# A change to a kernel

A Trainium2 kernel in raw Bass. Each change is traced through the code before it is run; then its result is given, and at the end why.

## The kernel

This version passes the check below.

~~~python
import concourse.bass as bass
from concourse import mybir
from contextlib import ExitStack
P = 128
def rectangles(n):
    room = -(-n * (n - 1) // 2 // P) * P
    for rows in range(n, 0, -1):
        found, j1, at = [], n, 0
        while j1 > 1:
            for r in range(min(rows, j1 - 1), 0, -1):
                rest = (j1 - r) * (j1 - r - 1) // 2
                left, step = j1 - r - 1, max(r - 1, 1)
                least = (left // step) * step * (step - 1) // 2
                if at + r * (j1 - 1) + rest + least <= room:
                    break
            found.append((j1 - r, j1, at))
            at += r * (j1 - 1)
            j1 -= r
        if at <= room:
            return found, room
    raise ValueError(n)
def dlrm_tower(nc, cold_ids, hot_ids, dense, cold, hot, w_dense, w_pairs, b1, w2, b2, w3, out):
    fp32, fp32r, int32 = mybir.dt.float32, mybir.dt.float32r, mybir.dt.int32
    ACT, ALU = mybir.ActivationFunctionType, mybir.AluOpType
    D, B = dense.shape
    HOT = len(hot)
    NC = 1 + len(cold)
    N = NC + HOT
    H1, H2 = w2.shape[1] * P, w2.shape[2]
    M1 = H1 // P
    SIDES = 2
    SB = SIDES * P
    STEPS = B // SB
    RECTANGLES, PLACES = rectangles(N)
    C = PLACES // P
    S = 32
    Q = 4
    GROUPS = [range(q, min(q + Q, len(cold))) for q in range(0, len(cold), Q)]
    NG = len(GROUPS)
    CH = [t.shape[0] // P for t in hot]
    assert all(t.shape[0] % P == 0 for t in hot)
    LOTS, h = [], 0
    while h < HOT:
        n = 2 if h + 1 < HOT and CH[h + 1] == CH[h] else 1
        LOTS.append(range(h, h + n))
        h += n
    NL = len(LOTS)
    PIECES = []
    for lot, tables in enumerate(LOTS):
        ch = CH[tables[0]]
        for chunks in (range(0, ch // 2), range(ch // 2, ch)) if len(tables) > 1 else (range(ch),):
            PIECES.append((lot, chunks))
    NP = len(PIECES)
    LAST_PIECE = [max(n for n, (of, _) in enumerate(PIECES) if of == lot) for lot in range(NL)]
    RING = 3
    PIECE = max(len(chunks) * len(LOTS[lot]) for lot, chunks in PIECES) * SB
    NT = 3
    VISITS = [("hot", 0, 0), ("cold", 0, 0), ("hot", 0, 1), ("cold", 0, 1), ("hot", 0, 2), ("cold", 0, 2),
              ("hot", 0, 3), ("cold", 0, 3), ("cold", 0, 4), ("cold", 1, 0), ("hot", 0, 4), ("cold", 1, 1),
              ("cold", 1, 2), ("cold", 1, 3), ("cold", 1, 4)]
    assert len(VISITS) == SIDES * NG + NL
    BANK = [n % NT for n in range(len(VISITS))]
    PER_STEP = [BANK.count(k) for k in range(NT)]
    COLD_PER_STEP = [sum(BANK[n] == k for n, v in enumerate(VISITS) if v[0] == "cold") for k in range(NT)]
    def visits(i):
        return VISITS
    def visit(i, what, side, q):
        n = visits(i).index((what, side, q))
        k = BANK[n]
        return k, i * PER_STEP[k] + BANK[:n].count(k)
    def cold_filled(i, side, q):
        order = visits(i)
        n = order.index(("cold", side, q))
        k = BANK[n]
        return k, i * COLD_PER_STEP[k] + sum(BANK[m] == k for m in range(n + 1) if order[m][0] == "cold")
    ctx = ExitStack()
    with ctx:
        def sb(name, shape, dt=fp32):
            return ctx.enter_context(nc.sbuf_tensor(name, shape, dt))
        def pb(name, shape):
            return ctx.enter_context(nc.psum_tensor(name, shape, fp32))
        def sem(name):
            return ctx.enter_context(nc.semaphore(name))
        idx = sb("idx", [P, STEPS * SIDES, NC - 1], int32)
        rows = [sb(f"rows{s}", [P, NC - 1, D]) for s in range(SIDES)]
        dense_in = sb("dense_in", [P, SB])
        featT = [sb(f"featT{s}", [P, P * N + S]) for s in range(SIDES)]
        pairs = [sb(f"pairs{s}", [P, PLACES]) for s in range(SIDES)]
        denseT = sb("denseT", [P, SB])
        ident = sb("ident", [P, P])
        sizes = sorted(set(CH))
        row_no_int = sb("row_no_int", [P, sum(sizes)], int32)
        ids_wide = sb("ids_wide", [P, HOT, SB], int32)
        onehot = [sb(f"onehot{o}", [P, PIECE], fp32r) for o in range(RING)]
        table = [[sb(f"table{h}_{x}", [P, CH[h], D], fp32r) for x in ("high", "low")] for h in range(HOT)]
        wd = sb("wd", [P, H1])
        wp = sb("wp", [P, C, H1])
        w2s = sb("w2s", [P, M1, H2])
        w3s = sb("w3s", [P, H2])
        b1s = sb("b1s", [P, M1])
        b2s = sb("b2s", [P, H2])
        y_col = sb("y_col", [P, STEPS, SIDES])
        RAW_PLACES = 5
        RAW = max(max(CH) * D, H1)
        sizes_of = {"hid1": M1 * SB, "weighed": SIDES * H2, "pairsT": C * SB, "square": (N - 1) * S}
        arena = sb("arena", [P, max(RAW_PLACES * RAW, sum(sizes_of.values()))])
        raw = [arena[:, k * RAW:(k + 1) * RAW] for k in range(RAW_PLACES)]
        view, at = {}, 0
        for name, size in sizes_of.items():
            view[name] = arena[:, at:at + size]
            at += size
        hid1 = view["hid1"].rearrange("p (m b) -> p m b", b=SB)
        weighed = view["weighed"].rearrange("p (s h) -> p s h", h=H2)
        pairsT = view["pairsT"].rearrange("p (c b) -> p c b", b=SB)
        square = view["square"].rearrange("p (j i) -> p j i", i=S)
        bankT = [pb(f"bankT{k}", [P, 512]) for k in range(NT)]
        gram = pb("gram", [P, S, S])
        bankH = [pb(f"bankH{k}", [P, 512]) for k in range(2)]
        row_no_bank = pb("row_no", [P, sum(sizes), 1])
        row_no = row_no_bank[:, :, :]
        idx_loaded = sem("idx_loaded")
        ids_loaded = [sem(f"ids_loaded{lot}") for lot in range(NL)]
        dense_loaded = sem("dense_loaded")
        rows_loaded = [[sem(f"rows_loaded{s}_{q}") for q in range(NG)] for s in range(SIDES)]
        small_loaded = sem("small_loaded")
        raw_loaded = [sem(f"raw_loaded{k}") for k in range(RAW_PLACES)]
        high_ready = sem("high_ready")
        split_ready = sem("split_ready")
        wd_ready = sem("wd_ready")
        ident_zero = sem("ident_zero")
        ident_ready = sem("ident_ready")
        row_no_counted = sem("row_no_counted")
        row_no_ready = sem("row_no_ready")
        slack_ready = sem("slack_ready")
        bankT_full = [sem(f"bankT_full{k}") for k in range(NT)]
        bankT_free = [sem(f"bankT_free{k}") for k in range(NT)]
        onehot_ready = sem("onehot_ready")
        onehot_used = sem("onehot_used")
        denseT_ready = sem("denseT_ready")
        gram_full = sem("gram_full")
        square_ready = sem("square_ready")
        pairs_ready = sem("pairs_ready")
        pairsT_full = sem("pairsT_full")
        pairsT_ready = sem("pairsT_ready")
        hid1_full = sem("hid1_full")
        hid1_ready = sem("hid1_ready")
        hid2_full = sem("hid2_full")
        last_hid1_full = sem("last_hid1_full")
        last_hid1_ready = sem("last_hid1_ready")
        last_hid2_full = sem("last_hid2_full")
        biased = sem("biased")
        y_ready = sem("y_ready")
        y_stored = [sem(f"y_stored{k}") for k in range(2)]
        SMALL = 6
        block = ctx.enter_context(nc.Block())
        def by_sample(side):
            return featT[side][:, 0:P * N].rearrange("p (b n) -> p b n", n=N)
        def row_no_of(h, chunks):
            k = sum(size for size in sizes if size < CH[h])
            return row_no[:, k + chunks[0]:k + chunks[-1] + 1, :]
        def hidden1_at(m):
            return bankH[m // 2][:, (m % 2) * SB:(m % 2 + 1) * SB]
        def last_hidden1_at(side, m):
            if side == 0:
                return bankH[m % 2][:, m // 2 * P:(m // 2 + 1) * P]
            g = m % 2 * (S // 2) + m // 2 * (P // S)
            return gram[:, g:g + P // S, :].rearrange("p g j -> p (g j)")
        def hidden2_at(side):
            return bankH[0][:, side * H2:(side + 1) * H2]
        def wait(eng, semaphore, value):
            if not isinstance(value, int) or value > 0:
                eng.wait_ge(semaphore, value)
        @block.sync
        def _(sp):
            def load_raw(n):
                k = n % RAW_PLACES
                wait(sp, split_ready, n - RAW_PLACES + 1)
                sp.dma_start(raw[k][:, 0:CH[n] * D], hot[n].rearrange("(p c) d -> p (c d)", p=P))\
                  .then_inc(raw_loaded[k], 16)
            def load_dense(i):
                wait(sp, denseT_ready, i)
                sp.dma_start(dense_in[:, :], dense[:, i * SB:(i + 1) * SB]).then_inc(dense_loaded, 16)
            def load_ids(i, lot):
                wait(sp, onehot_ready, (i - 1) * NP + LAST_PIECE[lot] + 1 if i else 0)
                h0, h1 = LOTS[lot][0], LOTS[lot][-1] + 1
                sp.dma_start(ids_wide[:, h0:h1, :].rearrange("p h b -> p (h b)"),
                             hot_ids[i:i + 1, h0 * SB:h1 * SB].partition_broadcast(P)).then_inc(ids_loaded[lot], 16)
            def store(i):
                sp.wait_ge(y_ready, i + 2)
                sp.dma_start(out[i, :, :], y_col[:, i, :])\
                  .then_inc(y_stored[i % 2], 16)
            sp.dma_start(idx[:, :, :].rearrange("p t f -> p (t f)"), cold_ids).then_inc(idx_loaded, 16)
            load_ids(0, 0)
            load_raw(0)
            load_raw(1)
            load_ids(0, 1)
            load_raw(2)
            load_raw(3)
            load_dense(0)
            load_raw(4)
            for lot in range(2, NL):
                load_ids(0, lot)
            for n in range(RAW_PLACES, HOT):
                load_raw(n)
            sp.dma_start(wd[:, :], w_dense[:, 0, :]).then_inc(small_loaded, 16)
            wait(sp, split_ready, HOT - RAW_PLACES + 1)
            sp.dma_start(raw[HOT % RAW_PLACES][:, 0:H1], w_dense[:, 1, :]).then_inc(raw_loaded[HOT % RAW_PLACES], 16)
            for dst, src in ((wp[:, :, :], w_pairs), (w2s[:, :, :], w2), (w3s[:, :], w3), (b1s[:, :], b1), (b2s[:, :], b2)):
                sp.dma_start(dst, src).then_inc(small_loaded, 16)
            for i in range(1, STEPS):
                for lot in range(NL):
                    load_ids(i, lot)
                load_dense(i)
                if i > 1:
                    store(i - 2)
            store(STEPS - 2)
            store(STEPS - 1)
            for k in range(2):
                sp.wait_ge(y_stored[k], STEPS // 2 * 16)
        @block.gpsimd
        def _(pool):
            nc.gpsimd.memset(ident[:, :], 0.0).then_inc(ident_zero, 1)
            at = 0
            for size in sizes:
                nc.gpsimd.iota(row_no_int[:, at:at + size], [[1, size]], base=0, channel_multiplier=size)\
                  .then_inc(row_no_counted, 1)
                at += size
            pool.wait_ge(ident_zero, 1)
            nc.gpsimd.affine_select(out=ident[:, :], in_=ident[:, :], compare_op=ALU.not_equal, fill=1.0,
                                    base=0, pattern=[[-1, P]], channel_multiplier=1).then_inc(ident_ready, 1)
            pool.wait_ge(idx_loaded, 16)
            for i in range(STEPS):
                for side in range(SIDES):
                    for q, group in enumerate(GROUPS):
                        if i:
                            k, count = cold_filled(i - 1, side, q)
                            pool.wait_ge(bankT_full[k], count)
                        for slot in group:
                            nc.gpsimd.indirect_dma_start(
                                rows[side][:, slot, :], None, cold[slot][:, :],
                                bass.IndirectOffsetOnAxis(ap=idx[:, i * SIDES + side, slot:slot + 1], axis=0),
                            ).then_inc(rows_loaded[side][q], 16)
        @block.tensor
        def _(pe):
            def hot_piece(i, n):
                lot, chunks = PIECES[n]
                k, count = visit(i, "hot", 0, lot)
                begun = n > 0 and PIECES[n - 1][0] == lot
                if not begun:
                    wait(pe, bankT_free[k], count)
                pe.wait_ge(onehot_ready, i * NP + (n + 1))
                for t, h in enumerate(LOTS[lot]):
                    if isinstance(i, int) and i == 0:
                        pe.wait_ge(split_ready, h + 1)
                    o = bankT[k][:, t * SB:(t + 1) * SB]
                    for m, c in enumerate(chunks):
                        at = (m * len(LOTS[lot]) + t) * SB
                        for x in range(2):
                            last = nc.tensor.matmul(o, table[h][x][:, c, :], onehot[n % RING][:, at:at + SB],
                                                    start=not begun, stop=c == CH[h] - 1 and x == 1,
                                                    skip_group_check=True)
                            begun = True
                last.then_inc(onehot_used, 1)
            def hot_lot(i, lot):
                for n in range(NP):
                    if PIECES[n][0] == lot:
                        hot_piece(i, n)
            def transpose_group(i, side, q):
                k, before = visit(i, "cold", side, q)
                pe.wait_ge(rows_loaded[side][q], i * (16 * len(GROUPS[q])) + 16 * len(GROUPS[q]))
                wait(pe, bankT_free[k], before)
                for n, slot in enumerate(GROUPS[q]):
                    last = nc.tensor.transpose(bankT[k][:, n * P:(n + 1) * P], rows[side][:, slot, :], ident[:, :])
                last.then_inc(bankT_full[k], 1)
            def products(i, side, half):
                if half == 0:
                    upto = visits(i).index(("hot", 0, NL - 1) if side == 0 else ("cold", 1, NG - 1))
                    for k in range(NT):
                        pe.wait_ge(bankT_free[k], i * PER_STEP[k] + BANK[:upto + 1].count(k))
                    wait(pe, square_ready, i * SIDES + side)
                x = featT[side]
                for g in range(half * S // 2, (half + 1) * S // 2):
                    for a in range(P // S):
                        at = (a * S + g) * N
                        last = nc.tensor.matmul(gram[a * S:(a + 1) * S, g, 0:N - 1], x[:, at:at + S],
                                                x[:, at + 1:at + N], start=True, stop=True)
                if half == 1:
                    last.then_inc(gram_full, 1)
            def transpose_pairs(i, side):
                pe.wait_ge(pairs_ready, i * SIDES + (side + 1))
                if side == 0:
                    pe.wait_ge(y_ready, i + 1)
                for c in range(C):
                    last = nc.tensor.transpose(bankH[side][:, c * P:(c + 1) * P], pairs[side][:, c * P:(c + 1) * P],
                                               ident[:, :])
                last.then_inc(pairsT_full, 1)
            def layer1(i, m):
                if m == 0:
                    pe.wait_ge(pairsT_ready, i * SIDES + SIDES)
                    pe.wait_ge(denseT_ready, i + 1)
                o, w = hidden1_at(m), slice(m * P, (m + 1) * P)
                nc.tensor.matmul(o, wd[:, w], denseT[:, :], start=True, stop=False)
                for c in range(C):
                    last = nc.tensor.matmul(o, wp[:, c, w], pairsT[:, c, :], start=False, stop=c == C - 1)
                if m % 2:
                    last.then_inc(hid1_full, 1)
            def layer2(i, side, terms):
                for c in terms:
                    if side == 0 and c % 2 == 0:
                        pe.wait_ge(hid1_ready, i * 2 + (c // 2 + 1))
                    last = nc.tensor.matmul(hidden2_at(side), hid1[:, c, side * P:(side + 1) * P], w2s[:, c, :],
                                            start=c == 0, stop=c == M1 - 1)
                if M1 - 1 in terms:
                    last.then_inc(hid2_full, 1)
            def last_pairs(i, side):
                pe.wait_ge(bankT_free[side], (i + 1) * PER_STEP[side])
                pe.wait_ge(pairs_ready, i * SIDES + (side + 1))
                for c in range(C):
                    last = nc.tensor.transpose(bankT[side][:, c * P:(c + 1) * P],
                                               pairs[side][:, c * P:(c + 1) * P], ident[:, :])
                last.then_inc(pairsT_full, 1)
            def last_layer1(i, side):
                if side == 0:
                    pe.wait_ge(denseT_ready, i + 1)
                    pe.wait_ge(y_ready, i + 1)
                pe.wait_ge(pairsT_ready, i * SIDES + (side + 1))
                b = slice(side * P, (side + 1) * P)
                for m in range(M1):
                    if m > 1:
                        pe.wait_ge(last_hid1_ready, side * M1 + (m - 1))
                    o, w = last_hidden1_at(side, m), slice(m * P, (m + 1) * P)
                    nc.tensor.matmul(o, wd[:, w], denseT[:, b], start=True, stop=False)
                    for c in range(C):
                        last = nc.tensor.matmul(o, wp[:, c, w], pairsT[:, c, b], start=False, stop=c == C - 1)
                    last.then_inc(last_hid1_full, 1)
            def last_layer2(side):
                for c in range(M1):
                    pe.wait_ge(last_hid1_ready, side * M1 + (c + 1))
                    last = nc.tensor.matmul(bankT[2 - 2 * side][:, 0:H2], hid1[:, c, side * P:(side + 1) * P],
                                            w2s[:, c, :], start=c == 0, stop=c == M1 - 1)
                last.then_inc(last_hid2_full, 1)
            def step(i, first=False):
                b = i - 1
                hot_piece(i, 0)
                if not first:
                    products(b, 1, 0)
                hot_piece(i, 1)
                if not first:
                    products(b, 1, 1)
                transpose_group(i, 0, 0)
                hot_lot(i, 1)
                transpose_group(i, 0, 1)
                hot_lot(i, 2)
                if not first:
                    transpose_pairs(b, 0)
                transpose_group(i, 0, 2)
                if not first:
                    transpose_pairs(b, 1)
                hot_lot(i, 3)
                if not first:
                    layer1(b, 0)
                    layer1(b, 1)
                transpose_group(i, 0, 3)
                if not first:
                    layer1(b, 2)
                    layer1(b, 3)
                transpose_group(i, 0, 4)
                transpose_group(i, 1, 0)
                hot_lot(i, 4)
                transpose_group(i, 1, 1)
                if not first:
                    layer2(b, 0, range(M1 // 2))
                products(i, 0, 0)
                if not first:
                    layer2(b, 0, range(M1 // 2, M1))
                transpose_group(i, 1, 2)
                if not first:
                    layer2(b, 1, range(M1 // 2))
                products(i, 0, 1)
                if not first:
                    layer2(b, 1, range(M1 // 2, M1))
                transpose_group(i, 1, 3)
                transpose_group(i, 1, 4)
            for side in range(SIDES):
                pe.wait_ge(slack_ready, side + 1)
            pe.wait_ge(ident_ready, 1)
            step(0, first=True)
            pe.wait_ge(small_loaded, SMALL * 16)
            pe.wait_ge(wd_ready, 1)
            with pe.Fori(1, STEPS) as i:
                step(i)
            last = STEPS - 1
            last_pairs(last, 0)
            products(last, 1, 0)
            products(last, 1, 1)
            last_layer1(last, 0)
            last_pairs(last, 1)
            last_layer2(0)
            last_layer1(last, 1)
            last_layer2(1)
        @block.scalar
        def _(act):
            def high(n):
                k = n % RAW_PLACES
                act.wait_ge(raw_loaded[k], (n // RAW_PLACES + 1) * 16)
                nc.scalar.copy(table[n][0][:, :, :].rearrange("p c d -> p (c d)"), raw[k][:, 0:CH[n] * D])\
                  .then_inc(high_ready, 1)
            def copy_cold(i, side, q):
                k, count = cold_filled(i, side, q)
                act.wait_ge(bankT_full[k], count)
                group = GROUPS[q]
                nc.scalar.copy(by_sample(side)[:, :, 1 + group[0]:1 + group[-1] + 1].rearrange("p b n -> p n b"),
                               bankT[k][:, 0:len(group) * P].rearrange("p (n b) -> p n b", b=P)).then_inc(bankT_free[k], 1)
            def copy_hot(i, lot):
                k, _ = visit(i, "hot", 0, lot)
                if i and lot == 0:
                    act.wait_ge(gram_full, i * SIDES)
                act.wait_ge(onehot_used, i * NP + LAST_PIECE[lot] + 1)
                group, first = LOTS[lot], NC + LOTS[lot][0]
                src = bankT[k][:, 0:len(group) * SB].rearrange("p (n s b) -> p n s b", s=SIDES, b=P)
                for side in range(SIDES):
                    last = nc.scalar.copy(by_sample(side)[:, :, first:first + len(group)].rearrange("p b n -> p n b"),
                                          src[:, :, side, :])
                last.then_inc(bankT_free[k], 1)
            def place_dense(i):
                act.wait_ge(dense_loaded, i * 16 + 16)
                for side in range(SIDES):
                    nc.scalar.copy(by_sample(side)[:, :, 0], dense_in[:, side * P:(side + 1) * P])
            def copy_dense(i):
                nc.scalar.copy(denseT[:, :], dense_in[:, :]).then_inc(denseT_ready, 1)
            def copy_pairs(i, side):
                act.wait_ge(pairsT_full, i * SIDES + (side + 1))
                bank = bankT[side] if i == STEPS - 1 else bankH[side]
                nc.scalar.copy(pairsT[:, :, side * P:(side + 1) * P],
                               bank[:, 0:C * P].rearrange("p (c b) -> p c b", b=P)).then_inc(pairsT_ready, 1)
            def hidden1(i, half):
                act.wait_ge(hid1_full, i * 2 + (half + 1))
                for m in (2 * half, 2 * half + 1):
                    last = nc.scalar.activation(hid1[:, m, :], hidden1_at(m), ACT.Relu, bias=b1s[:, m:m + 1])
                last.then_inc(hid1_ready, 1)
            def last_hidden1(side):
                for m in range(M1):
                    act.wait_ge(last_hid1_full, side * M1 + (m + 1))
                    nc.scalar.activation(hid1[:, m, side * P:(side + 1) * P], last_hidden1_at(side, m), ACT.Relu,
                                         bias=b1s[:, m:m + 1]).then_inc(last_hid1_ready, 1)
            def step(i):
                b = i - 1
                copy_hot(i, 0)
                copy_cold(i, 0, 0)
                copy_hot(i, 1)
                copy_cold(i, 0, 1)
                copy_hot(i, 2)
                copy_pairs(b, 0)
                copy_cold(i, 0, 2)
                copy_pairs(b, 1)
                copy_hot(i, 3)
                place_dense(i)
                hidden1(b, 0)
                copy_cold(i, 0, 3)
                hidden1(b, 1)
                copy_dense(i)
                copy_cold(i, 0, 4)
                copy_cold(i, 1, 0)
                copy_hot(i, 4)
                copy_cold(i, 1, 1)
                copy_cold(i, 1, 2)
                copy_cold(i, 1, 3)
                copy_cold(i, 1, 4)
            for h in range(5):
                high(h)
            copy_hot(0, 0)
            copy_cold(0, 0, 0)
            place_dense(0)
            high(5)
            copy_hot(0, 1)
            copy_cold(0, 0, 1)
            for h in (6, 7, 8):
                high(h)
            copy_hot(0, 2)
            copy_cold(0, 0, 2)
            copy_hot(0, 3)
            copy_cold(0, 0, 3)
            copy_cold(0, 0, 4)
            copy_cold(0, 1, 0)
            copy_hot(0, 4)
            copy_cold(0, 1, 1)
            copy_cold(0, 1, 2)
            copy_cold(0, 1, 3)
            copy_cold(0, 1, 4)
            copy_dense(0)
            act.wait_ge(small_loaded, SMALL * 16)
            act.wait_ge(split_ready, HOT)
            act.wait_ge(wd_ready, 1)
            for i in range(1, STEPS):
                step(i)
            last = STEPS - 1
            copy_pairs(last, 0)
            last_hidden1(0)
            copy_pairs(last, 1)
            last_hidden1(1)
        @block.vector
        def _(dve):
            def low(n):
                k = n % RAW_PLACES
                dve.wait_ge(high_ready, n + 1)
                nc.vector.tensor_tensor(table[n][1][:, :, :].rearrange("p c d -> p (c d)"), raw[k][:, 0:CH[n] * D],
                                        table[n][0][:, :, :].rearrange("p c d -> p (c d)").bitcast(fp32), ALU.subtract)\
                  .then_inc(split_ready, 1)
            def piece(i, n):
                lot, chunks = PIECES[n]
                dve.wait_ge(ids_loaded[lot], i * 16 + 16)
                same = [m for m in range(n) if m % RING == n % RING]
                if same:
                    dve.wait_ge(onehot_used, i * NP + same[-1] + 1)
                elif i:
                    dve.wait_ge(onehot_used, (i - 1) * NP + max(m for m in range(NP) if m % RING == n % RING) + 1)
                h0, h1 = LOTS[lot][0], LOTS[lot][-1] + 1
                width = (h1 - h0) * SB
                shape = [P, len(chunks), width]
                made = onehot[n % RING][:, 0:len(chunks) * width].rearrange("p (c b) -> p c b", b=width)
                given = ids_wide[:, h0:h1, :].rearrange("p h b -> p (h b)").unsqueeze(1).broadcast_to(shape)
                nc.vector.tensor_tensor(made, given, row_no_of(h0, chunks).broadcast_to(shape), ALU.is_equal)\
                  .then_inc(onehot_ready, 1)
            def triangle(i, side):
                dve.wait_ge(gram_full, i * SIDES + (side + 1))
                wait(dve, pairs_ready, i * SIDES + side)
                nc.vector.transpose(square[:, :, :], gram[:, :, 0:N - 1].rearrange("p g j -> p j g"))\
                  .then_inc(square_ready, 1)
                wait(dve, pairsT_full, (i - 1) * SIDES + (side + 1))
                dve.wait_ge(square_ready, i * SIDES + (side + 1))
                for j0, j1, at in RECTANGLES:
                    width = j1 - 1
                    last = nc.vector.tensor_copy(
                        pairs[side][:, at:at + (j1 - j0) * width].rearrange("p (j i) -> p j i", i=width),
                        square[:, j0 - 1:j1 - 1, 0:width])
                last.then_inc(pairs_ready, 1)
            def results(i):
                dve.wait_ge(hid2_full, i * SIDES + SIDES)
                both = bankH[0][:, :].rearrange("p (s h) -> p s h", h=H2)
                nc.vector.tensor_tensor(both, both, b2s[:, :].unsqueeze(1).broadcast_to([P, SIDES, H2]), ALU.add)\
                  .then_inc(biased, 1)
                dve.wait_ge(biased, i + 1)
                for side in range(SIDES):
                    last = nc.vector.scalar_tensor_tensor(weighed[:, side, :], hidden2_at(side), 0.0, w3s[:, :],
                                                          ALU.max, ALU.mult, accum_out=y_col[:, i, side:side + 1])
                last.then_inc(y_ready, 1)
            def last_results(i, side):
                dve.wait_ge(last_hid2_full, side + 1)
                units = bankT[2 - 2 * side][:, 0:H2]
                nc.vector.tensor_tensor(units, units, b2s[:, :], ALU.add).then_inc(biased, 1)
                dve.wait_ge(biased, i + side + 1)
                last = nc.vector.scalar_tensor_tensor(weighed[:, side, :], units, 0.0, w3s[:, :], ALU.max, ALU.mult,
                                                      accum_out=y_col[:, i, side:side + 1])
                if side == SIDES - 1:
                    last.then_inc(y_ready, 1)
            for side in range(SIDES):
                nc.vector.memset(featT[side][:, P * N:P * N + S], 0.0).then_inc(slack_ready, 1)
            nc.vector.memset(y_col[:, :, :], 0.0).then_inc(y_ready, 1)
            dve.wait_ge(row_no_counted, len(sizes))
            nc.vector.tensor_copy(row_no, row_no_int[:, :].unsqueeze(2)).then_inc(row_no_ready, 1)
            dve.wait_ge(row_no_ready, 1)
            for n in range(RING):
                piece(0, n)
            for h in range(4):
                low(h)
            piece(0, 3)
            low(4)
            low(5)
            piece(0, 4)
            piece(0, 5)
            low(6)
            piece(0, 6)
            low(7)
            low(8)
            piece(0, 7)
            piece(0, 8)
            dve.wait_ge(raw_loaded[HOT % RAW_PLACES], HOT // RAW_PLACES * 16 + 16)
            dve.wait_ge(small_loaded, SMALL * 16)
            nc.vector.tensor_tensor(wd[:, :], wd[:, :], raw[HOT % RAW_PLACES][:, 0:H1], ALU.add).then_inc(wd_ready, 1)
            dve.wait_ge(wd_ready, 1)
            for n in range(RING):
                piece(1, n)
            triangle(0, 0)
            for i in range(1, STEPS):
                piece(i, RING)
                piece(i, RING + 1)
                triangle(i - 1, 1)
                for n in range(RING + 2, NP):
                    piece(i, n)
                if i < STEPS - 1:
                    for n in range(RING):
                        piece(i + 1, n)
                triangle(i, 0)
                results(i - 1)
            triangle(STEPS - 1, 1)
            for side in range(SIDES):
                last_results(STEPS - 1, side)
N_TABLES = 26
N_HOT = 9
def kernel(**inputs):
    import numpy as _np
    import concourse.bacc as _bacc
    from concourse import mybir as _mybir
    from concourse.bass_utils import run_bass_kernel_spmd as _run
    dense, ids = _np.asarray(inputs["r_dense_features"]), _np.asarray(inputs["ids"])
    tables = [_np.asarray(inputs[f"tbl_{f}"]) for f in range(N_TABLES)]
    w1, w2, w3 = (_np.asarray(inputs[n]) for n in ("W_top1", "W_top2", "W_top3"))
    b, d, n, h1, h2 = *dense.shape, N_TABLES + 1, w1.shape[1], w2.shape[1]
    by_size = sorted(range(N_TABLES), key=lambda f: len(tables[f]))
    hot, cold = by_size[:N_HOT], sorted(by_size[N_HOT:])
    filled = {f: _np.pad(tables[f], ((0, -len(tables[f]) % P), (0, 0))) for f in hot}
    feature = [0] + [1 + f for f in cold + hot]
    found, places = rectangles(n)
    w_pairs = _np.zeros((places, h1), w1.dtype)
    row = {}
    for i in range(n):
        for j in range(i + 1, n):
            row[i, j] = d + len(row)
    for j0, j1, at in found:
        for j in range(j0, j1):
            for i in range(j):
                pair = tuple(sorted((feature[i], feature[j])))
                w_pairs[at + (j - j0) * (j1 - 1) + i] = w1[row[pair]]
    w_pairs = w_pairs.reshape(-1, P, h1).transpose(1, 0, 2)
    w_dense = _np.stack([w1[0:d], w1[d + len(row):]], axis=1)
    step = 2 * P
    arrays = {
        "cold_ids": ids[:, cold].reshape(b // P, P, -1).transpose(1, 0, 2).reshape(P, -1),
        "hot_ids": ids[:, hot].reshape(b // step, step, -1).transpose(0, 2, 1).reshape(b // step, -1),
        "dense": dense.T,
        **{f"tbl_{f}": filled.get(f, tables[f]) for f in range(N_TABLES)},
        "w_dense": w_dense, "w_pairs": w_pairs,
        "b1": _np.asarray(inputs["b_top1"]).reshape(-1, P).T,
        "w2": w2.reshape(-1, P, h2).transpose(1, 0, 2),
        "b2": _np.broadcast_to(_np.asarray(inputs["b_top2"]).reshape(1, -1), (P, h2)),
        "w3": _np.broadcast_to(w3.reshape(1, -1), (P, h2)),
    }
    nc = _bacc.Bacc("TRN2", target_bir_lowering=False, num_devices=1)
    given = {k: _np.ascontiguousarray(a) for k, a in arrays.items()}
    ap = {k: nc.dram_tensor(f"in_{k}", a.shape, _mybir.dt.from_np(a.dtype), kind="ExternalInput").ap()
          for k, a in given.items()}
    out = nc.dram_tensor("out_y", (b // step, P, 2), _mybir.dt.float32, kind="ExternalOutput").ap()
    dlrm_tower(nc, ap["cold_ids"], ap["hot_ids"], ap["dense"], [ap[f"tbl_{f}"] for f in cold],
               [ap[f"tbl_{f}"] for f in hot], ap["w_dense"], ap["w_pairs"],
               ap["b1"], ap["w2"], ap["b2"], ap["w3"], out)
    r = _run(nc, [{f"in_{k}": a for k, a in given.items()}], core_ids=[0])
    return _np.asarray(r.results[0]["out_y"]).transpose(0, 2, 1).reshape(b, 1)
~~~

## The check

Each version is built for the chip and then run in the instruction-level simulator with its race detector on. The run must end, and the outputs must be finite and agree with the reference within bounds. A version can fail by a data race, a semaphore race, a deadlock, NaN or inf, wrong values, a read of memory that it has not written, or a refusal by the build. The simulator fills memory that was never written with NaN and refuses most reads of bytes that still belong to an earlier tile.

## Change 1, to the kernel above

~~~diff
--- before.py
+++ after.py
@@ -34,6 +34,8 @@
     RECTANGLES, PLACES = rectangles(N)
     C = PLACES // P
     S = 32
+    PARTS = P // S
+    RAW_PLACES = 4
     Q = 4
     GROUPS = [range(q, min(q + Q, len(cold))) for q in range(0, len(cold), Q)]
     NG = len(GROUPS)
@@ -84,7 +86,7 @@
         idx = sb("idx", [P, STEPS * SIDES, NC - 1], int32)
         rows = [sb(f"rows{s}", [P, NC - 1, D]) for s in range(SIDES)]
         dense_in = sb("dense_in", [P, SB])
-        featT = [sb(f"featT{s}", [P, P * N + S]) for s in range(SIDES)]
+        featT = [sb(f"featT{s}", [P, PARTS // 2, S, 2, S]) for s in range(SIDES)]
         pairs = [sb(f"pairs{s}", [P, PLACES]) for s in range(SIDES)]
         denseT = sb("denseT", [P, SB])
         ident = sb("ident", [P, P])
@@ -100,9 +102,8 @@
         b1s = sb("b1s", [P, M1])
         b2s = sb("b2s", [P, H2])
         y_col = sb("y_col", [P, STEPS, SIDES])
-        RAW_PLACES = 5
         RAW = max(max(CH) * D, H1)
-        sizes_of = {"hid1": M1 * SB, "weighed": SIDES * H2, "pairsT": C * SB, "square": (N - 1) * S}
+        sizes_of = {"hid1": M1 * SB, "weighed": SIDES * H2, "pairsT": C * SB, "square": (N - 1) * S, "taken": S * (N - 1)}
         arena = sb("arena", [P, max(RAW_PLACES * RAW, sum(sizes_of.values()))])
         raw = [arena[:, k * RAW:(k + 1) * RAW] for k in range(RAW_PLACES)]
         view, at = {}, 0
@@ -113,6 +114,7 @@
         weighed = view["weighed"].rearrange("p (s h) -> p s h", h=H2)
         pairsT = view["pairsT"].rearrange("p (c b) -> p c b", b=SB)
         square = view["square"].rearrange("p (j i) -> p j i", i=S)
+        taken = view["taken"].rearrange("p (g j) -> p g j", j=N - 1)
         bankT = [pb(f"bankT{k}", [P, 512]) for k in range(NT)]
         gram = pb("gram", [P, S, S])
         bankH = [pb(f"bankH{k}", [P, 512]) for k in range(2)]
@@ -138,6 +140,7 @@
         onehot_used = sem("onehot_used")
         denseT_ready = sem("denseT_ready")
         gram_full = sem("gram_full")
+        gram_taken = sem("gram_taken")
         square_ready = sem("square_ready")
         pairs_ready = sem("pairs_ready")
         pairsT_full = sem("pairsT_full")
@@ -154,7 +157,9 @@
         SMALL = 6
         block = ctx.enter_context(nc.Block())
         def by_sample(side):
-            return featT[side][:, 0:P * N].rearrange("p (b n) -> p b n", n=N)
+            return featT[side][:, :, :, :, :].rearrange("p t g s n -> p n t s g")
+        def pair_grams():
+            return gram[:, :, :].rearrange("p (g s) j -> p g s j", s=2)
         def row_no_of(h, chunks):
             k = sum(size for size in sizes if size < CH[h])
             return row_no[:, k + chunks[0]:k + chunks[-1] + 1, :]
@@ -200,7 +205,7 @@
             load_raw(4)
             for lot in range(2, NL):
                 load_ids(0, lot)
-            for n in range(RAW_PLACES, HOT):
+            for n in range(RAW_PLACES + 1, HOT):
                 load_raw(n)
             sp.dma_start(wd[:, :], w_dense[:, 0, :]).then_inc(small_loaded, 16)
             wait(sp, split_ready, HOT - RAW_PLACES + 1)
@@ -277,15 +282,23 @@
                     upto = visits(i).index(("hot", 0, NL - 1) if side == 0 else ("cold", 1, NG - 1))
                     for k in range(NT):
                         pe.wait_ge(bankT_free[k], i * PER_STEP[k] + BANK[:upto + 1].count(k))
-                    wait(pe, square_ready, i * SIDES + side)
+                wait(pe, gram_taken, (i * SIDES + side) * 2 + half)
                 x = featT[side]
                 for g in range(half * S // 2, (half + 1) * S // 2):
-                    for a in range(P // S):
-                        at = (a * S + g) * N
-                        last = nc.tensor.matmul(gram[a * S:(a + 1) * S, g, 0:N - 1], x[:, at:at + S],
-                                                x[:, at + 1:at + N], start=True, stop=True)
-                if half == 1:
-                    last.then_inc(gram_full, 1)
+                    for t in range(PARTS // 2):
+                                last = nc.tensor.matmul(pair_grams()[2 * t * S:2 * (t + 1) * S, g % (S // 2), :, 0:N - 1],
+                                                x[:, t, g, :, :].rearrange("p s n -> p (s n)"), x[:, t, g, :, 1:N],
+                                                start=True, stop=True)
+                last.then_inc(gram_full, 1)
+            def last_products(i):
+                for k in range(NT):
+                    pe.wait_ge(bankT_free[k], (i + 1) * PER_STEP[k])
+                pe.wait_ge(gram_taken, (i * SIDES + 1) * 2)
+                for g in range(S):
+                    for a in range(PARTS):
+                        last = nc.tensor.matmul(gram[a * S:(a + 1) * S, g, 0:N - 1], featT[1][:, a // 2, g, a % 2, :],
+                                                featT[1][:, a // 2, g, a % 2, 1:N], start=True, stop=True)
+                last.then_inc(gram_full, 1)
             def transpose_pairs(i, side):
                 pe.wait_ge(pairs_ready, i * SIDES + (side + 1))
                 if side == 0:
@@ -391,8 +404,7 @@
                 step(i)
             last = STEPS - 1
             last_pairs(last, 0)
-            products(last, 1, 0)
-            products(last, 1, 1)
+            last_products(last)
             last_layer1(last, 0)
             last_pairs(last, 1)
             last_layer2(0)
@@ -409,25 +421,40 @@
                 k, count = cold_filled(i, side, q)
                 act.wait_ge(bankT_full[k], count)
                 group = GROUPS[q]
-                nc.scalar.copy(by_sample(side)[:, :, 1 + group[0]:1 + group[-1] + 1].rearrange("p b n -> p n b"),
-                               bankT[k][:, 0:len(group) * P].rearrange("p (n b) -> p n b", b=P)).then_inc(bankT_free[k], 1)
+                nc.scalar.copy(by_sample(side)[:, 1 + group[0]:1 + group[-1] + 1],
+                               bankT[k][:, 0:len(group) * P].rearrange("p (n t s g) -> p n t s g", t=PARTS // 2, s=2, g=S))\
+                  .then_inc(bankT_free[k], 1)
             def copy_hot(i, lot):
                 k, _ = visit(i, "hot", 0, lot)
                 if i and lot == 0:
-                    act.wait_ge(gram_full, i * SIDES)
+                    act.wait_ge(gram_full, i * SIDES * 2)
                 act.wait_ge(onehot_used, i * NP + LAST_PIECE[lot] + 1)
                 group, first = LOTS[lot], NC + LOTS[lot][0]
-                src = bankT[k][:, 0:len(group) * SB].rearrange("p (n s b) -> p n s b", s=SIDES, b=P)
+                src = bankT[k][:, 0:len(group) * SB].rearrange("p (n b) -> p n b", b=SB)
                 for side in range(SIDES):
-                    last = nc.scalar.copy(by_sample(side)[:, :, first:first + len(group)].rearrange("p b n -> p n b"),
-                                          src[:, :, side, :])
+                    last = nc.scalar.copy(by_sample(side)[:, first:first + len(group)],
+                                          src[:, :, side * P:(side + 1) * P]
+                                          .rearrange("p n (t s g) -> p n t s g", t=PARTS // 2, s=2, g=S))
                 last.then_inc(bankT_free[k], 1)
             def place_dense(i):
                 act.wait_ge(dense_loaded, i * 16 + 16)
                 for side in range(SIDES):
-                    nc.scalar.copy(by_sample(side)[:, :, 0], dense_in[:, side * P:(side + 1) * P])
+                    nc.scalar.copy(by_sample(side)[:, 0], dense_in[:, side * P:(side + 1) * P]
+                                   .rearrange("p (t s g) -> p t s g", t=PARTS // 2, s=2, g=S))
             def copy_dense(i):
                 nc.scalar.copy(denseT[:, :], dense_in[:, :]).then_inc(denseT_ready, 1)
+            def take_grams(i, side, half):
+                n = (i * SIDES + side) * 2 + half
+                act.wait_ge(gram_full, n + 1)
+                if half == 0:
+                    wait(act, square_ready, i * SIDES + side)
+                if n == 0:
+                    act.wait_ge(split_ready, HOT)
+                for a in range(PARTS):
+                    mine = slice(a * S, (a + 1) * S)
+                    last = nc.scalar.copy(taken[mine, half * S // 2:(half + 1) * S // 2, :],
+                                          pair_grams()[mine, :, a % 2, 0:N - 1])
+                last.then_inc(gram_taken, 1)
             def copy_pairs(i, side):
                 act.wait_ge(pairsT_full, i * SIDES + (side + 1))
                 bank = bankT[side] if i == STEPS - 1 else bankH[side]
@@ -445,6 +472,8 @@
                                          bias=b1s[:, m:m + 1]).then_inc(last_hid1_ready, 1)
             def step(i):
                 b = i - 1
+                take_grams(b, 1, 0)
+                take_grams(b, 1, 1)
                 copy_hot(i, 0)
                 copy_cold(i, 0, 0)
                 copy_hot(i, 1)
@@ -463,7 +492,9 @@
                 copy_cold(i, 1, 0)
                 copy_hot(i, 4)
                 copy_cold(i, 1, 1)
+                take_grams(i, 0, 0)
                 copy_cold(i, 1, 2)
+                take_grams(i, 0, 1)
                 copy_cold(i, 1, 3)
                 copy_cold(i, 1, 4)
             for h in range(5):
@@ -484,7 +515,9 @@
             copy_cold(0, 1, 0)
             copy_hot(0, 4)
             copy_cold(0, 1, 1)
+            take_grams(0, 0, 0)
             copy_cold(0, 1, 2)
+            take_grams(0, 0, 1)
             copy_cold(0, 1, 3)
             copy_cold(0, 1, 4)
             copy_dense(0)
@@ -522,10 +555,14 @@
                 nc.vector.tensor_tensor(made, given, row_no_of(h0, chunks).broadcast_to(shape), ALU.is_equal)\
                   .then_inc(onehot_ready, 1)
             def triangle(i, side):
-                dve.wait_ge(gram_full, i * SIDES + (side + 1))
+                n = (i * SIDES + side) * 2
+                if n < 4 * STEPS - 2:
+                    dve.wait_ge(gram_taken, n + 2)
+                else:
+                    dve.wait_ge(gram_full, n + 1)
                 wait(dve, pairs_ready, i * SIDES + side)
-                nc.vector.transpose(square[:, :, :], gram[:, :, 0:N - 1].rearrange("p g j -> p j g"))\
-                  .then_inc(square_ready, 1)
+                mine = taken[:, :, :] if n < 4 * STEPS - 2 else gram[:, :, 0:N - 1]
+                nc.vector.transpose(square[:, :, :], mine.rearrange("p g j -> p j g")).then_inc(square_ready, 1)
                 wait(dve, pairsT_full, (i - 1) * SIDES + (side + 1))
                 dve.wait_ge(square_ready, i * SIDES + (side + 1))
                 for j0, j1, at in RECTANGLES:
@@ -554,7 +591,7 @@
                 if side == SIDES - 1:
                     last.then_inc(y_ready, 1)
             for side in range(SIDES):
-                nc.vector.memset(featT[side][:, P * N:P * N + S], 0.0).then_inc(slack_ready, 1)
+                nc.vector.memset(featT[side][:, :, :, :, N:S].rearrange("p t g s n -> p (t g s) n"), 0.0).then_inc(slack_ready, 1)
             nc.vector.memset(y_col[:, :, :], 0.0).then_inc(y_ready, 1)
             dve.wait_ge(row_no_counted, len(sizes))
             nc.vector.tensor_copy(row_no, row_no_int[:, :].unsqueeze(2)).then_inc(row_no_ready, 1)
~~~

### Trace

1. Hunks in order.
- Constants: `PARTS` = 4; `RAW_PLACES` goes from 5 to 4.
- `featT` becomes [P, 2, 32, 2, 32], in order t, g, s, n.
- The arena gains the view `taken`.
- A semaphore `gram_taken` is added.
- `by_sample` becomes p n t s g; `pair_grams` views `gram` as 16 g × 2 s.
- The sync queue's later raw loads start at `RAW_PLACES + 1`.
- `products` makes 64-row matmuls and signals per half; `last_products` is new.
- The scalar copies take new layouts; `take_grams` is added at six call sites.
- `triangle` reads `taken`, except for the last one, which reads `gram`.
- The slack memset covers n = 27..31.

2. Sizes. N = 27, NC = 18, HOT = 9. PLACES = 384, so C = 3. The bank views imply M1 = 4 and H2 = 256; the pieces number 9 in 5 lots. Table row counts and STEPS come from unprinted inputs.

3. Does the ring of four raw places still line up? `load_raw(0..3)` wait for nothing. `load_raw(4)` needs `split_ready` 1, and tables 5 to 8 need 2, 3, 4, 5. `range(RAW_PLACES + 1, HOT)` gives 5..8, so nothing is loaded twice or skipped. `w_dense` goes to `raw[1]` after `split_ready` 6, which is `low(5)`, the last user of that place. `raw_loaded[1]` reaches 16, 32, 48, and the vector wait is 9 // 4 * 16 + 16 = 48. The counts agree.

4. Can the startup stall? `high(4)` needs `low(0)`, which follows pieces 0..2. Those need only lots 0 and 1, loaded before `load_raw(4)`; `load_dense(0)` also precedes it. `high(5)` follows `copy_hot(0, 0)`, which needs pieces 0 and 1 and tables 0 and 1. `high(8)` needs `low(4)`, which does not depend on it. No cycle appears.

5. Does `taken` overlap live raw data? Offsets in elements are `hid1` 0–1024, `weighed` to 1536, `pairsT` to 2304, `square` to 3136, `taken` 3136–3968. The first writer waits `split_ready` 9, so every table load and split is finished. It does not wait `wd_ready`, however, and `w_dense` occupies [RAW, RAW+512). A collision needs RAW between 2625 and 3967, so a largest table of 21 to 30 chunks. At 21 chunks the arena, three one-hot buffers and that table's two halves take at least 6144 × 21 = 129024 bytes. Eight other tables take at least 8192, and the remaining buffers about 79360. The sum, 216576, exceeds the usable space of about 208 KiB. The overlap therefore cannot occur in a version that fits.

6. Space. `featT` grows by 2 × 608 × 4 = 4864 bytes. The arena changes with RAW, which is not printed, so the total cannot be formed. With eight chunks everywhere it falls from 5120 to 4096 elements, leaving a net growth of 768 bytes.

7. Do samples and features agree? Sample b = 64t + 32s + g. All three copy kinds split the source as t, s, g. For t = 1, g = 17 the matmul writes partitions 64..127, `gram` rows 2 and 3, columns 0..25. For a = 3, s = 1: `pair_grams()[96:128, :, 1, 0:26]` goes to `taken[96:128, 16:32, :]`, so g = 17 lands at index 17. That is the diagonal block, the product of one sample with itself. The 32-block transpose turns g into the partition 32a + g, which is the sample number, and the feature row into i. `pairs` keeps its meaning.

8. Is every read byte written? The stationary operand reads n = 0..31. The copies fill 0..26 and the memset fills 27..31 over all t, g, s, with `slack_ready` 2 awaited. Each half writes all 16 × 2 rows of `gram`; columns 26..31 are never read. Each product has `start=True` and no successor that accumulates, so the bit clearing over a bank and quadrant in the Trainium skill's page "PSUM — Partial Sum Buffer" costs nothing.

9. Can the tensor engine overwrite `gram` too early? The wait is `gram_taken` ≥ (2i + side)·2 + half. At step 0 it is 0, then 1; for (0, 1) it is 2 and 3; for (5, 0) it is 20 and 21. All earlier halves have been copied. `last_products` waits 4·STEPS − 2, every preceding half. `triangle(last, 1)` waits `gram_full` 4·STEPS − 1, exactly its single increment. The later reuse of `gram` for the last layer 1 still follows `pairs_ready` through `pairsT_ready`.

10. Can `taken` be overwritten while the vector engine reads it? Half 0 waits `square_ready` 2i + side, after the previous transpose; half 1 uses the other sixteen rows. `triangle` waits `gram_taken` n + 2. Both directions are ordered.

11. Does step i deadlock? Scalar first runs `take_grams(b, 1, 0)`, needing `square_ready` 2b + 1, from `triangle(b, 0)` in the earlier vector trip. The tensor engine reaches `products(b, 1, 0)` after piece 0, already made, and half 1 needs only that take. Later, `products(i, 0, 1)` needs `take_grams(i, 0, 0)`, which precedes `copy_cold(i, 1, 2)` and follows `copy_cold(i, 1, 1)`, already transposed. Groups 2, 3, 4 of side 1 need banks released by visits 9, 10, 11, all copied earlier. `triangle(i - 1, 1)`, needed by `take_grams(i, 0, 0)`, runs after piece 4, which needs piece 1 used. No ring closes, at the first, middle or last trip.

12. `copy_hot` rewrites `featT` after `gram_full` ≥ 4i, all four halves of step i − 1. That matches the doubled increments.

13. Operands. The pair product has shapes [64, 2, 26], 64 columns starting at 0 or 64, inside one bank since 64 divides 512. `take_grams` starts at quadrants and reads two banks, which the Trainium skill's page "Advanced Engine Details and Errata" allows.

14. The cold copies of four tables and the paired hot copies have a destination with n, t, s, g steps 1, 2048, 32, 64, four free dims that do not merge. The page "SBUF — State Buffer" in the Trainium skill speaks of a 4-D layout of step and count pairs, with partitions separate. The Trainium skill does not say whether ACTIVATE carries fewer; a 64-byte instruction with scale, bias and alpha leaves little room. This stays open as a build risk.

15. Weighing. Counts, layout, ordering and startup all hold. The riskiest new access is the overwrite of `gram` by half 1, closed by `wait(pe, gram_taken, (i * SIDES + side) * 2 + half)`. The remaining doubt is a refusal of the four-dim scalar destination. The forecast is a pass, with moderate confidence.

Verdict before the run: it passes the check (chance of passing: 60 in 100).

### Result

The version passed the check. It also gave the right result on a Trainium2 chip.

## Why change 1 passed

A near version failed with a data race:

~~~text
RaceCondition: Single-core race (core 0)
WRITE(arena) without proper synchronization with prior op WRITE(arena) that updates raw_loaded0 to 32, but this WRITE only waited on raw_loaded0 >= 16. Both are SDMA packets (numbered per (queue, engine) ring, over the whole run, in the order their producers registered them): prior is packets on HWDGE queue of SP (qSPDynamicHW) engines 0,1,2,3,4,5,6,7,8,9,10,11,12,13,14,15 (#8 on engine 0); current is packets on HWDGE queue of SP (qSPDynamicHW) engines 0,1,2,3,4,5,6,7,8,9,10,11,12,13,14,15 (#12 on engine 0): same ring (engine 0), but no packet from #8 up to (not including) #12 carries DMB or W [cut]
[cut]
~~~

From that version to this one:

~~~diff
--- before.py
+++ after.py
@@ -206,5 +206,5 @@
             for lot in range(2, NL):
                 load_ids(0, lot)
-            for n in range(RAW_PLACES, HOT):
+            for n in range(RAW_PLACES + 1, HOT):
                 load_raw(n)
             sp.dma_start(wd[:, :], w_dense[:, 0, :]).then_inc(small_loaded, 16)
~~~

The place most easily broken is the load order of the raw ring. The sync queue spells out `load_raw(0)` to `load_raw(4)` by hand. That suited five places, where `range(RAW_PLACES, HOT)` gave 5 to 8. With `RAW_PLACES` at 4 the same range would begin at 4 and load table 4 twice. `range(RAW_PLACES + 1, HOT)` again gives 5 to 8, each table once.

The near version ran with that repeat. Both calls go to place 0 and both wait only `split_ready` 1. The first raises `raw_loaded[0]` from 16 to 32. The second writes the same arena bytes knowing only that `low(0)` is done, which implies 16. That is the message's pair: a prior write that "updates raw_loaded0 to 32" and a write that "only waited on raw_loaded0 >= 16". The message names no call, but only these two loads fit: the first raise of `raw_loaded[0]` to 32 is `load_raw(4)`, and the other later writer of place 0, `load_raw(8)`, waits for 32 through `low(4)` and `high(4)`.

The deciding rule is in the Trainium skill's DMA page and in the message: being on one queue does not order two DMAs that write the same bytes, and a wait for the first one's full increment before the second is issued does. In this version the next write to place 0 is `load_raw(8)`, after `split_ready` 5. `low(4)` gives that count, and it follows `high(4)`, which waits `raw_loaded[0]` 32.

The trace in hindsight. The forecast was right. Step 3 decided it: "nothing is loaded twice or skipped" is exactly what the near version breaks, and its counts recompute (waits 2 to 5, then 6; `raw_loaded[1]` 16, 32, 48). No step misleads the forecast. Step 5's sum recounts to 129024 + 8192 + 79360 = 216576, above the usable space of about 208 KiB, and needs no printed table size, since it takes the smallest tables with which the overlap could occur. Step 8's "columns 26..31 are never read" holds for the takes and transposes only: the last layer 1 of side 1 reuses whole rows of `gram` and reads those columns, after writing them. In step 10 the other sixteen rows are a thin reason: half 1 is protected by the `square_ready` wait that half 0 made earlier on the scalar queue. Step 14's remark that the instruction "leaves little room" was a guess; the result settles that doubt, as the four-dim scalar destinations built, passed and gave the right result on the chip.

To carry over. When a ring's size constant changes, recount every hand-unrolled load against the loop that continues it: a start tied to the constant can repeat or skip an entry, and a repeated DMA into one place has no wait on the first.
